# A change to a kernel

A Trainium2 kernel in Tile for eight cores. Each change is traced through the code before it is run; then its result is given, and at the end why.

## The inputs

From the reference program:

~~~python
kernel_name = 'mk_recurrent_d1_jaxref_r8_1856e0'
~~~

The reference program's inputs, by name, type and shape, before any split over the cores:

~~~text
L0_attn_x: bfloat16 [2, 1024, 512]
L0_attn_w_qkv: bfloat16 [1536, 512]
L0_attn_b_qkv: bfloat16 [1536]
L0_attn_w_out: bfloat16 [512, 512]
L0_attn_b_out: bfloat16 [512]
L0_ffn_w_gate: bfloat16 [8, 170, 64]
L0_ffn_w_up: bfloat16 [8, 170, 64]
L0_ffn_w_down: bfloat16 [8, 64, 170]
~~~

## The kernel

This version passes the check below.

~~~python
import numpy as np
import ml_dtypes
import concourse.bass as bass
import concourse.tile as tile
from concourse import mybir
from concourse.masks import make_identity
BF = mybir.dt.bfloat16
F32 = mybir.dt.float32
AF = mybir.ActivationFunctionType
ALU = mybir.AluOpType
AX = mybir.AxisListType
def input_shard_spec():
    return {"L0_attn_x": ("core_a", None, None)}
def _oct_struct():
    triples = [(1, 2, 3), (1, 4, 5), (1, 7, 6), (2, 4, 6), (2, 5, 7), (3, 4, 7), (3, 6, 5)]
    s = np.zeros((8, 8, 8), np.int64)
    s[0, 0, 0] = 1
    for i in range(1, 8):
        s[0, i, i] = 1
        s[i, 0, i] = 1
        s[i, i, 0] = -1
    for a, b, c in triples:
        for x, y, z in ((a, b, c), (b, c, a), (c, a, b)):
            s[x, y, z] = 1
            s[y, x, z] = -1
    return s
OCT = _oct_struct()
def _sign(i, k):
    return int(OCT[i ^ k, i, k])
def _tables():
    bf = ml_dtypes.bfloat16
    pos = np.arange(1024, dtype=np.float64)
    kal = np.zeros((4, 5, 4, 2, 1024), np.float32)
    qal = np.zeros((4, 5, 4, 2, 1024), np.float32)
    for r in range(4):
        for g in range(2):
            for j in range(4):
                v = (2.0 ** (-(8 * r + 2 * j + g + 1) / 4.0)) * pos
                a1 = v.astype(bf).astype(np.float64)
                a2 = (v - a1).astype(bf).astype(np.float64)
                a3 = (v - a1 - a2).astype(bf).astype(np.float64)
                kal[r, 0, j, g] = 1.0
                kal[r, 1, j, g] = a1
                kal[r, 2, j, g] = a2
                kal[r, 3, j, g] = a3
                kal[r, 4, j, g] = 1.0
                qal[r, 1:4, j, g] = 1.0
                qal[r, 4, j, g] = -v
    signs = np.zeros((128, 4), np.float32)
    for v, (s0, s1) in enumerate(((1, 1), (1, -1), (-1, 1), (-1, -1))):
        signs[:64, v] = s0
        signs[64:, v] = s1
    mk = np.zeros((128, 2, 128), np.float32)
    for p in range(128):
        mk[p, 0, p + 1 :] = -1e30
        mk[p, 1, :p] = -1e30
    return kal.astype(bf), qal.astype(bf), signs, mk.astype(bf)
VAR = {(1, 1): 0, (1, -1): 1, (-1, 1): 2, (-1, -1): 3}
def kernel(tc, ins, outs):
    nc = tc.nc
    x = ins["L0_attn_x"]
    wqkv = ins["L0_attn_w_qkv"]
    bqkv = ins["L0_attn_b_qkv"]
    wout = ins["L0_attn_w_out"]
    bout = ins["L0_attn_b_out"]
    wg, wu, wd = ins["L0_ffn_w_gate"], ins["L0_ffn_w_up"], ins["L0_ffn_w_down"]
    out = outs[0]
    kal_np, qal_np, signs_np, mk_np = _tables()
    t_kal = nc.inline_tensor(kal_np, name="t_kal")
    t_qal = nc.inline_tensor(qal_np, name="t_qal")
    t_signs = nc.inline_tensor(signs_np, name="t_signs")
    t_mk = nc.inline_tensor(mk_np, name="t_mk")
    groups = [list(range(8))]
    with (
        tc.sbuf_pool(name="const", bufs=1) as cp,
        tc.sbuf_pool(name="work", bufs=2) as wp,
        tc.sbuf_pool(name="pexp", bufs=6) as pp,
        tc.psum_pool(name="ps_s", bufs=3) as ps_s,
        tc.psum_pool(name="ps_st", bufs=2) as ps_st,
        tc.psum_pool(name="ps_o", bufs=1) as ps_o,
        tc.psum_pool(name="ps_m", bufs=2) as ps_m,
    ):
        pid = nc.sync.partition_id()
        r4 = pid % 4
        gpid = nc.gpsimd.partition_id()
        gr4 = gpid % 4
        tb4 = nc.tensor.partition_id() // 4 * 4
        xt = cp.tile([128, 8, 512], BF, name="xt")
        xv = x[0].rearrange("(t p) d -> p t d", p=128)
        nc.sync.dma_start(out=xt[:, 0:2], in_=xv[:, 0:2])
        nc.scalar.dma_start(out=xt[:, 2:4], in_=xv[:, 2:4])
        wq3 = cp.tile([128, 3, 512], BF, name="wq3")
        nc.sync.dma_start(
            out=wq3[:], in_=wqkv.rearrange("(k r) c -> r k c", k=3)[bass.ds(r4 * 128, 128)]
        )
        nc.scalar.dma_start(out=xt[:, 4:6], in_=xv[:, 4:6])
        nc.scalar.dma_start(out=xt[:, 6:8], in_=xv[:, 6:8])
        b3 = cp.tile([128, 3, 1], BF, name="b3")
        nc.sync.dma_start(
            out=b3[:], in_=bqkv.rearrange("(k r o) -> r k o", k=3, o=1)[bass.ds(r4 * 128, 128)]
        )
        mk = cp.tile([128, 2, 128], BF, name="mk")
        nc.sync.dma_start(out=mk[:], in_=t_mk[:])
        ident = cp.tile([128, 128], BF, name="ident")
        eps = cp.tile([128, 1], F32, name="eps")
        nc.gpsimd.memset(eps[:], 1e-5)
        warm = cp.tile([128, 1], F32, name="warm")
        nc.scalar.activation(warm[:], eps[:], AF.Sqrt)
        make_identity(nc, ident[:])
        kaug = cp.tile([128, 2, 1024], BF, name="kaug")
        nc.gpsimd.memset(kaug[:].rearrange("p g q -> p (g q)").bitcast(F32), 0.0)
        qp = cp.tile([128, 2, 4, 1024], BF, name="qp")
        nc.gpsimd.memset(qp[:].rearrange("p g j q -> p (g j q)").bitcast(F32), 0.0)
        nc.gpsimd.dma_start(
            out=kaug[0:20], in_=t_kal[bass.ds(gr4, 1)].rearrange("o r j g q -> (o r j) g q")
        )
        for j in range(4):
            nc.gpsimd.dma_start(
                out=qp[j : 17 + j : 4, :, j],
                in_=t_qal[bass.ds(gr4, 1)].rearrange("o r j g q -> (o r) j g q")[:, j],
            )
        wgu = cp.tile([85, 2, 2, 8, 64], BF, name="wgu")
        for m, w in enumerate((wg, wu)):
            for h in range(2):
                nc.scalar.dma_start(out=wgu[:, m, h], in_=w.rearrange("j (h p) d -> h p j d", h=2)[h])
        wdn = cp.tile([128, 4, 170], BF, name="wdn")
        nc.scalar.dma_start(out=wdn[:], in_=wd.rearrange("(t j) d o -> (j d) t o", j=2))
        signs = cp.tile([128, 4], F32, name="signs")
        nc.sync.dma_start(out=signs[:], in_=t_signs[:])
        wo = cp.tile([128, 4, 512], BF, name="wo")
        nc.sync.dma_start(out=wo[:], in_=wout.rearrange("(t p) c -> p t c", p=128))
        xo = cp.tile([128, 2, 512], BF, name="xo")
        for h in range(2):
            nc.sync.dma_start(out=xo[:, h], in_=x[0, bass.ds(512 * h + r4 * 128, 128), :])
        bo = cp.tile([128, 512], BF, name="bo")
        nc.gpsimd.memset(bo[:].bitcast(F32), 0.0)
        nc.sync.dma_start(out=bo[0:1, :], in_=bout.rearrange("(o c) -> o c", o=1))
        ones_f = cp.tile([128, 128], F32, name="ones_f")
        nc.gpsimd.memset(ones_f[:], 1.0)
        ones_r = cp.tile([128, 128], BF, name="ones_r")
        nc.gpsimd.memset(ones_r[:], 0.0)
        nc.gpsimd.memset(ones_r[0:1, :], 1.0)
        mt = cp.tile([128, 8, 2, 128], BF, name="mt")
        nc.gpsimd.memset(mt[:].rearrange("p t g c -> p (t g c)").bitcast(F32), 0.0)
        vv = cp.tile([128, 8, 8, 18], BF, name="vv")
        nc.gpsimd.memset(vv[:, :, :, 16:18], 1.0)
        zeros = cp.tile([128, 128], BF, name="zeros")
        nc.gpsimd.memset(zeros[:], 0.0)
        bias = cp.tile([128, 3], F32, name="bias")
        def st_tile(shape, dt):
            return ps_st.tile(shape, dt, name="st", tag="st")
        def s_tile(shape, dt):
            return ps_s.tile(shape, dt, name="s", tag="s")
        def m_tile(shape, dt):
            return ps_m.tile(shape, dt, name="m", tag="m")
        rr = [0]
        def h_tile(shape, dt):
            rr[0] ^= 1
            return (s_tile if rr[0] else st_tile)(shape, dt)
        mv = cp.tile([128, 8, 2], F32, name="mv")
        rstd = cp.tile([128, 8], F32, name="rstd")
        nmr = cp.tile([128, 8], F32, name="nmr")
        xn = cp.tile([128, 8, 512], BF, name="xn")
        xnT = cp.tile([128, 4, 1024], BF, name="xnT")
        xoT = cp.tile([128, 4, 4, 256], BF, name="xoT")
        def ln(ts, eng):
            for t in ts:
                st6 = wp.tile([128, 6], F32, name="st6", tag="st6", bufs=4)
                nc.vector.bn_stats(out=st6[:], in_=xt[:, t])
                nc.vector.bn_aggr(out=mv[:, t], in_=st6[:])
            a, b = ts[0], ts[-1] + 1
            sd = wp.tile([128, b - a], F32, name="sd", tag="sd")
            nc.scalar.activation(sd[:], mv[:, a:b, 1], AF.Sqrt, bias=eps[:])
            nc.vector.reciprocal(rstd[:, a:b], sd[:])
            nc.vector.scalar_tensor_tensor(
                out=nmr[:, a:b], in0=mv[:, a:b, 0], scalar=-1.0, in1=rstd[:, a:b], op0=ALU.mult, op1=ALU.mult
            )
            for t in ts:
                eng.tensor_scalar(
                    xn[:, t], xt[:, t], rstd[:, t : t + 1], nmr[:, t : t + 1], op0=ALU.mult, op1=ALU.add
                )
        def xT(t):
            ps = s_tile([128, 2, 4, 128], BF)
            for u in range(2):
                for c in range(4):
                    nc.tensor.transpose(ps[:, u, c], xn[:, t + u, 128 * c : 128 * c + 128], ident[:])
            return ps
        wqkT = cp.tile([128, 2, 4, 128], BF, name="wqkT")
        wvT = cp.tile([128, 4, 128], BF, name="wvT")
        perm = ident[:].rearrange("p (j g d) -> p g d j", j=4, g=2)
        for kind in (1, 0):
            ps = h_tile([128, 4, 128], F32)
            for c in range(4):
                nc.tensor.matmul(
                    ps[:, c].rearrange("p (g d j) -> p g d j", g=2, j=4), wq3[:, kind, 128 * c : 128 * c + 128], perm,
                    start=True, stop=True,
                )
            nc.scalar.copy(wqkT[:, kind], ps[:])
        permc = cp.tile([128, 128], BF, name="permc")
        nc.vector.tensor_copy(permc[:].rearrange("p (g d j) -> p g d j", g=2, j=4), perm)
        ps = h_tile([128, 2], F32)
        nc.tensor.matmul(ps[:], permc[:], b3[:, 0:2].rearrange("p k o -> p (k o)"), start=True, stop=True)
        nc.scalar.copy(bias[:, 0:2], ps[:])
        nc.gpsimd.tensor_copy(bias[:, 2:3], b3[:, 2])
        ps = h_tile([128, 4, 128], BF)
        for c in range(4):
            nc.tensor.transpose(ps[:, c], wq3[:, 2, 128 * c : 128 * c + 128], ident[:])
        nc.scalar.copy(wvT[:], ps[:])
        qd = cp.tile([128, 2, 1024], BF, name="qd")
        def proj(hf):
            cs = slice(512 * hf, 512 * hf + 512)
            for kind in (1, 0):
                ps = h_tile([128, 512], F32)
                for c in range(4):
                    nc.tensor.matmul(ps[:], wqkT[:, kind, c], xnT[:, c, cs], start=(c == 0), stop=(c == 3))
                for g in range(2):
                    gs = slice(64 * g, 64 * g + 64)
                    if kind == 1:
                        nc.scalar.activation(kaug[64:128, g, cs], ps[gs], AF.Identity, bias=bias[gs, 1:2])
                    else:
                        nc.vector.tensor_scalar(
                            qd[64:128, g, cs], ps[gs], bias[gs, 0:1], 0.25, op0=ALU.add, op1=ALU.mult
                        )
            for j in range(4):
                eng = (nc.sync, nc.gpsimd, nc.scalar, nc.sync)[j]
                eng.dma_start(out=qp[64 + j : 128 : 4, :, j, cs], in_=qd[64 + j : 128 : 4, :, cs])
            ps = h_tile([128, 4, 128], F32)
            for u in range(4):
                t = 4 * hf + u
                for c in range(4):
                    nc.tensor.matmul(
                        ps[:, u], xnT[:, c, 128 * t : 128 * t + 128], wvT[:, c], start=(c == 0), stop=(c == 3)
                    )
            nc.scalar.copy(
                vv[:, 4 * hf : 4 * hf + 4, :, 0:16], ps[:].rearrange("p u (h d) -> p u h d", h=8)
            )
        def turn(t, eng):
            ps = xT(t)
            eng(xnT[:, :, 128 * t : 128 * t + 256].rearrange("p c (u q) -> p u c q", u=2), ps[:])
        def own_dma(hf):
            nc.sync.dma_start(
                out=xoT[:, :, 0, 128 * hf : 128 * hf + 128], in_=xnT[:, :, bass.ds(512 * hf + r4 * 128, 128)]
            )
        sums = cp.tile([128, 3], F32, name="sums")
        nc.gpsimd.memset(sums[:], 0.0)
        junk = cp.tile([128, 1024], BF, name="junk")
        mean = cp.tile([128, 3], F32, name="mean")
        thr = cp.tile([128, 3], F32, name="thr")
        nthr = cp.tile([128, 3], F32, name="nthr")
        prod = cp.tile([128, 2], F32, name="prod")
        zhalf = prod[:, 1:2]
        tgu = cp.tile([85, 2, 2, 512], BF, name="tgu")
        wgu_f = wgu[:].rearrange("p m h j d -> p m h (j d)")
        tdn = cp.tile([128, 4, 170], BF, name="tdn")
        tT = cp.tile([128, 4, 2, 2, 170], BF, name="tT")
        aD = cp.tile([85, 2, 4, 512], BF, name="aD")
        woT = cp.tile([128, 4, 512], BF, name="woT")
        def ternary(dst, src, m, np_):
            tmp = wp.tile(list(src.shape), BF, name="tern", tag="tern")
            nc.vector.tensor_scalar(tmp[:], src, nthr[0:np_, m : m + 1], None, op0=ALU.is_lt)
            nc.vector.scalar_tensor_tensor(
                out=dst, in0=src, scalar=thr[0:np_, m : m + 1], in1=tmp[:], op0=ALU.is_gt, op1=ALU.subtract
            )
        def absums():
            for m in range(2):
                nc.scalar.activation(
                    junk[0:85], wgu[:, m].rearrange("p h j d -> p (h j d)"), AF.Abs, accum_out=sums[0:85, m : m + 1]
                )
            nc.scalar.activation(
                junk[:, 0:680], wdn[:].rearrange("p t o -> p (t o)"), AF.Abs, accum_out=sums[:, 2:3]
            )
        def scales():
            ps = m_tile([128, 3], F32)
            nc.tensor.matmul(ps[:], ones_f[:], sums[:], start=True, stop=True)
            nc.vector.tensor_scalar(mean[:], ps[:], 1.0 / 87040.0, None, op0=ALU.mult)
            nc.vector.tensor_scalar(thr[:], mean[:], 0.5, None, op0=ALU.mult)
            nc.vector.tensor_scalar(nthr[:], mean[:], -0.5, None, op0=ALU.mult)
            nc.vector.tensor_mul(prod[:, 0:1], mean[:, 0:1], mean[:, 1:2])
            nc.vector.scalar_tensor_tensor(
                out=prod[:, 1:2], in0=prod[:, 0:1], scalar=0.25, in1=mean[:, 2:3], op0=ALU.mult, op1=ALU.mult
            )
            for m in range(2):
                ternary(tgu[:, m], wgu_f[:, m], m, 85)
            ternary(tdn[:], wdn[:], 2, 128)
        def prep():
            for v in range(1, 4):
                nc.gpsimd.tensor_scalar(
                    xoT[:, :, v], xoT[:, :, 0], signs[:, v : v + 1], 1.0, op0=ALU.mult, op1=ALU.mult
                )
            for m in range(2):
                ps = m_tile([128, 4, 2, 86], BF)
                for jp in range(4):
                    for h in range(2):
                        nc.tensor.transpose(
                            ps[:, jp, h, 0:85], tgu[:, m, h, 128 * jp : 128 * jp + 128], ident[0:85, 0:85]
                        )
                nc.vector.tensor_copy(
                    tT[:, :, 0, m].rearrange("p j (h o) -> p j h o", h=2), ps[:, :, :, 0:85]
                )
                yield
            nc.sync.dma_start(out=tT[0:64, :, 1], in_=tT[64:128, :, 0])
            nc.sync.dma_start(out=tT[64:128, :, 1], in_=tT[0:64, :, 0])
            for c2 in range(2):
                ps = m_tile([128, 2, 4, 128], BF)
                for u in range(2):
                    c = 2 * c2 + u
                    for t in range(4):
                        nc.tensor.transpose(ps[:, u, t], wo[:, t, 128 * c : 128 * c + 128], ident[:])
                psf = ps[:].rearrange("p u t c -> p u (t c)")
                (nc.vector.tensor_copy if c2 == 0 else nc.scalar.copy)(woT[:, 2 * c2 : 2 * c2 + 2], psf)
                yield
            ps = m_tile([85, 2, 4, 128], BF)
            for h in range(2):
                for t in range(4):
                    nc.tensor.transpose(ps[:, h, t], tdn[:, t, 85 * h : 85 * h + 85], ident[:])
            psf = ps[:].rearrange("p h t c -> p h (t c)")
            nc.vector.tensor_copy(aD[:, :, 0], psf)
            nc.scalar.mul(aD[:, :, 1], psf, -1.0)
            nc.gpsimd.tensor_copy(aD[:, :, 2:4], aD[:, :, 0:2])
            yield
        ln([0, 1], nc.vector)
        turn(0, nc.vector.tensor_copy)
        ln([2, 3], nc.vector)
        turn(2, nc.scalar.copy)
        absums()
        proj(0)
        own_dma(0)
        ln([4, 5], nc.vector)
        ln([6, 7], nc.vector)
        nc.scalar.activation(warm[:], eps[:], AF.Exp)
        scales()
        turn(4, nc.vector.tensor_copy)
        turn(6, nc.scalar.copy)
        proj(1)
        own_dma(1)
        gout = cp.tile([128, 2, 512], F32, name="gout")
        hbs = [cp.tile([128, 8, 170], BF, name=f"hb{t}") for t in range(2)]
        hTs = [cp.tile([85, 16, 128], BF, name=f"hT{t}") for t in range(2)]
        def gate(tt, k):
            ps = m_tile([128, 2, 170], F32)
            for c in range(4):
                J = (2 * c) ^ k
                v = VAR[(_sign(2 * c, k), _sign(2 * c + 1, k))]
                nc.tensor.matmul(
                    ps[:], xoT[:, c, v, 128 * tt : 128 * tt + 128], tT[:, J // 2, J % 2],
                    start=(c == 0), stop=(c == 3),
                )
            th = wp.tile([128, 170], F32, name="th", tag="th")
            nc.scalar.activation(th[:], ps[:, 0], AF.Tanh, scale=thr[:, 0:1])
            gu = wp.tile([128, 2, 170], F32, name="gu", tag="gu")
            nc.scalar.copy(gu[:], ps[:])
            pr = wp.tile([128, 170], F32, name="pr", tag="pr")
            nc.gpsimd.tensor_mul(pr[:], gu[:, 0], gu[:, 1])
            pt_ = wp.tile([128, 170], F32, name="pt_", tag="pt_")
            nc.gpsimd.tensor_mul(pt_[:], pr[:], th[:])
            nc.gpsimd.tensor_add(hbs[tt][:, k], pt_[:], pr[:])
        def hturn(tt, q):
            ps = m_tile([85, 8, 128], BF)
            for u in range(8):
                nc.tensor.transpose(
                    ps[:, u], hbs[tt][:].rearrange("p k (h o) -> p (k h) o", h=2)[:, 8 * q + u], ident[:]
                )
            nc.vector.tensor_copy(hTs[tt][:, 8 * q : 8 * q + 8], ps[:])
        def down(tt, kk):
            ps = m_tile([128, 128], F32)
            n = 0
            for i in range(8):
                k0, k1 = 2 * kk, 2 * kk + 1
                j0, j1 = i ^ k0, i ^ k1
                b0 = j0 + (0 if _sign(i, k0) > 0 else 8)
                b1 = j1 + (0 if _sign(i, k1) > 0 else 8)
                while b1 < b0:
                    b1 += 16
                for h in range(2):
                    rhs = aD[:, h].rearrange("p s c -> p (s c)")
                    step = b1 - b0
                    rhs = rhs.rearrange("p (b d) -> p b d", d=64)[:, b0 : b1 + 1 : step]
                    nc.tensor.matmul(
                        ps[:].rearrange("p (a d) -> p a d", a=2), hTs[tt][:, 2 * i + h], rhs,
                        start=(n == 0), stop=(n == 15),
                    )
                    n += 1
            tz = wp.tile([128, 128], F32, name="tz", tag="tz")
            nc.scalar.activation(tz[:], ps[:], AF.Tanh, scale=zhalf)
            zc = wp.tile([128, 128], F32, name="zc", tag="zc")
            nc.scalar.mul(zc[:], ps[:], zhalf)
            nc.gpsimd.tensor_mul(tz[:], tz[:], zc[:])
            nc.gpsimd.tensor_add(gout[:, tt, 128 * kk : 128 * kk + 128], tz[:], zc[:])
        def ffn_pieces():
            A, B = 1, 0
            P = [(gate, A, k) for k in range(5)] + [(hturn, A, 0)] + [(gate, A, k) for k in range(5, 8)]
            P += [(gate, B, 0), (hturn, A, 1), (gate, B, 1)]
            P += [(down, A, 0), (gate, B, 2), (down, A, 1), (gate, B, 3), (down, A, 2), (gate, B, 4), (down, A, 3)]
            P += [(hturn, B, 0), (gate, B, 5), (gate, B, 6), (gate, B, 7)]
            P += [None, (hturn, B, 1), (down, B, 0), (down, B, 1), (down, B, 2), (down, B, 3)]
            return P
        osend = [cp.tile([128, 8, 128], BF, name=f"osend{h}") for h in range(2)]
        orecv = [cp.tile([128, 8, 128], BF, name=f"orecv{h}") for h in range(2)]
        def max_pieces(c):
            return [(u, ch, j) for u in range(2) for ch in range(1 if c < 2 else 2) for j in range(4)]
        def s_width(c, u, ch):
            return min(128 * (2 * c + u + 1) - 512 * ch, 512)
        def s_piece(c, g, u, ch, j):
            qt = 2 * c + u
            n = s_width(c, u, ch)
            ps = s_tile([128, 512], F32)
            nc.tensor.matmul(
                ps[:, 0:n], qp[:, g, j, 128 * qt : 128 * qt + 128], kaug[:, g, 512 * ch : 512 * ch + n],
                start=True, stop=128 * qt - 512 * ch >= n, skip_group_check=True,
            )
            return ps
        def s_mask(c, u, ch, ps):
            diag = 128 * (2 * c + u) - 512 * ch
            if diag < 512:
                nc.tensor.matmul(
                    ps[:, diag : diag + 128], ident[:], mk[:, 0], start=False, stop=True, skip_group_check=True
                )
        pms = {}
        def s_max(c, g, u, ch, j, ps):
            n = s_width(c, u, ch)
            qt = 2 * c + u
            if c < 2:
                nc.vector.tensor_reduce(
                    out=mt[:, qt, g, j : j + 1], in_=ps[:, 0:n], axis=AX.X, op=ALU.max, negate=True
                )
                return
            if (c, g) not in pms:
                pms[c, g] = wp.tile([128, 2, 4, 2], F32, name="pm", tag="pm")
            nc.vector.tensor_reduce(
                out=pms[c, g][:, u, j, ch : ch + 1], in_=ps[:, 0:n], axis=AX.X, op=ALU.max
            )
        def max_combine(c, g):
            if c >= 2:
                nc.vector.tensor_reduce(
                    out=mt[:, 2 * c : 2 * c + 2, g, 0:4],
                    in_=pms[c, g][:], axis=AX.X, op=ALU.max, negate=True,
                )
        def max_post(c, g):
            ps = m_tile([128, 2, 128], BF)
            for u in range(2):
                nc.tensor.transpose(ps[:, u], mt[:, 2 * c + u, g], ident[:])
            mr = wp.tile([4, 256], BF, name="mr", tag="mr")
            nc.vector.tensor_copy(mr[:], ps[0:4].rearrange("p u q -> p (u q)"))
            for j in range(4):
                eng = nc.sync if j % 2 == 0 else nc.gpsimd
                eng.dma_start(out=qp[j : j + 1, g, j, 256 * c : 256 * c + 256], in_=mr[j : j + 1])
        def st_unit(c, g, j, kp):
            ps = st_tile([128, 512], F32)
            for kk in range(2):
                kb = 2 * kp + kk
                q0 = 256 * c + (128 if (kp == c and kk == 1) else 0)
                n = 256 * (c + 1) - q0
                nc.tensor.matmul(
                    ps[:, 256 * kk : 256 * kk + n], kaug[:, g, 128 * kb : 128 * kb + 128],
                    qp[:, g, j, q0 : q0 + n], start=(kk == 0), stop=(kp < c), skip_group_check=True,
                )
            return ps
        def st_exp(c, g, j, kp, ps):
            w = 512 if kp < c else 384
            if kp == c:
                for kk in range(2):
                    nc.tensor.matmul(
                        ps[:, 256 * kk : 256 * kk + 128], ident[:], mk[:, 1], start=False, stop=True,
                        skip_group_check=True,
                    )
            pt = pp.tile([128, 512], BF, name="pt", tag="pt")
            nc.scalar.activation(pt[:, 0:w], ps[:, 0:w], AF.Exp)
            return pt
        def pv(c, g, j, kp, pt, ops):
            for kk in range(2):
                kb = 2 * kp + kk
                for u in range(1 if (kp == c and kk == 1) else 0, 2):
                    col = 256 * kk + (0 if (kp == c and kk == 1) else 128 * u)
                    nc.tensor.matmul(
                        ops[:, u, 2 * j + g, 0:17], pt[:, col : col + 128], vv[:, kb, 2 * j + g, 0:17],
                        start=False, stop=False, skip_group_check=True,
                    )
        def norm_chunk(c, ops):
            rc = wp.tile([128, 2, 8, 1], F32, name="rc", tag="rc")
            nc.vector.reciprocal(rc[:], ops[:, :, :, 16:17])
            on = wp.tile([128, 2, 8, 16], BF, name="on", tag="on")
            nc.vector.tensor_mul(on[:], ops[:, :, :, 0:16], rc[:].to_broadcast([128, 2, 8, 16]))
            return on
        def send_chunk(c, on):
            h, s = c // 2, 2 * (c % 2)
            ps = m_tile([128, 2, 128], BF)
            for u in range(2):
                nc.tensor.transpose(ps[:, u], on[:, u].rearrange("p h d -> p (h d)"), ident[:])
            nc.vector.tensor_scalar(osend[h][:, s : s + 2], ps[:], bias[:, 2:3], None, op0=ALU.add)
            nc.scalar.activation(osend[h][:, s + 4 : s + 6], ps[:], AF.Identity, bias=bias[:, 2:3])
        def exchange_half(h):
            with tc.collective(replica_groups=groups, shared_outs=[orecv[h][:]], sems=1) as cc:
                (recv,) = cc.sems
                inc = cc.remote_dma_broadcast_einops(
                    orecv[h][:], osend[h][:], remote_sem=recv, rearrange="R p S f -> S p R f"
                )
                cc.wait_inc(recv, inc, acquire=[orecv[h][:]])
        def finish_half(h, parts):
            n = 512 // parts
            for i in range(parts):
                cs = slice(n * i, n * i + n)
                ps = m_tile([128, n], F32)
                nc.tensor.matmul(ps[:], ones_r[:], bo[:, cs], start=True, stop=False)
                for R in range(4):
                    nc.tensor.matmul(
                        ps[:], orecv[h][:, bass.ds(tb4 + R, 1)].rearrange("p o f -> p (o f)"), woT[:, R, cs],
                        start=False, stop=(R == 3),
                    )
                sg = wp.tile([128, n], F32, name="sg", tag="sg")
                nc.vector.tensor_mul(sg[:], ps[:], gout[:, h, cs])
                yo = cp.tile([128, n], BF, name=f"yown{h}{i}")
                ya = cp.tile([128, 8, n], BF, name=f"yall{h}{i}")
                nc.vector.tensor_add(yo[:], sg[:], xo[:, h, cs])
                with tc.collective(replica_groups=groups, shared_outs=[ya[:]], sems=1) as cc:
                    (recv,) = cc.sems
                    inc = cc.remote_dma_broadcast_einops(ya[:], yo[:], remote_sem=recv, repeat="R p f -> S p R f")
                    cc.wait_inc(recv, inc, acquire=[ya[:]])
                for b in range(2):
                    eng = nc.sync if b == 0 else nc.scalar
                    eng.dma_start(
                        out=out[b, 512 * h : 512 * h + 512, cs].rearrange("(r p) d -> p r d", p=128),
                        in_=ya[:, 4 * b : 4 * b + 4],
                    )
        def fill_gen():
            yield from prep()
            for p in ffn_pieces():
                if p is not None:
                    p[0](*p[1:])
                yield
        order = (0, 2, 3, 1)
        steps = [(c, g) for c in order for g in range(2)]
        units = [(c, g, j, kp) for c, g in steps for kp in range(c + 1) for j in range(4)]
        pieces = [(c, g) + p for c, g in steps for p in max_pieces(c)]
        cum_u, cum_p = [0], [0]
        for c, g in steps:
            cum_u.append(cum_u[-1] + 4 * (c + 1))
            cum_p.append(cum_p[-1] + len(max_pieces(c)))
        LEAD = 3
        marks = [(max(cum_u[n] - LEAD, 0), cum_p[n + 1]) for n in range(len(steps))]
        n_piece = 0
        def piece_target(i):
            prev = (0, cum_p[1])
            for a, p in marks[1:]:
                if i < a:
                    return prev[1] + -(-(p - prev[1]) * (i - prev[0] + 1) // (a - prev[0]))
                prev = (a, p)
            return prev[1]
        def run_pieces(upto):
            nonlocal_piece = state["piece"]
            while nonlocal_piece < upto:
                c, g, u, ch, j = pieces[nonlocal_piece]
                ps = s_piece(c, g, u, ch, j)
                s_mask(c, u, ch, ps)
                s_max(c, g, u, ch, j, ps)
                if (u, ch, j) == max_pieces(c)[-1]:
                    max_combine(c, g)
                    max_post(c, g)
                nonlocal_piece += 1
            state["piece"] = nonlocal_piece
        state = {"piece": 0, "filled": 0}
        run_pieces(cum_p[1])
        fill = fill_gen()
        n_fill = 36
        opss = {}
        pend, sends = [], []
        def do_pv(c, g, j, kp, pt):
            if c not in opss:
                opss[c] = ps_o.tile([128, 2, 8, 17], F32, name="ops", tag="ops")
                nc.tensor.matmul(
                    opss[c][:].rearrange("p a b d -> p (a b d)"), zeros[:], bo[:, 0:272], start=True, stop=False,
                    skip_group_check=True,
                )
            pv(c, g, j, kp, pt, opss[c])
            if (g, j, kp) == (1, 3, c):
                sends.append((c, norm_chunk(c, opss[c])))
        def do_send():
            c, on = sends.pop(0)
            send_chunk(c, on)
            if c == 3:
                exchange_half(1)
            if c == 1:
                exchange_half(0)
        def unit_step(i, un):
            pt = st_exp(*un, st_unit(*un))
            run_pieces(piece_target(i))
            while sends:
                do_send()
            while pend:
                u, p = pend.pop(0)
                do_pv(*u, p)
            pend.append((un, pt))
            want = 2 * (i + 1) if i < 8 else 16 + (i - 7) * 20 // 50
            while state["filled"] < min(want, n_fill):
                next(fill, None)
                state["filled"] += 1
            if i == len(units) - 5:
                finish_half(1, 1)
        n_auto = len(units) - 14
        for i, un in enumerate(units[:n_auto]):
            unit_step(i, un)
        manual = tc.manual_schedule(engines={mybir.EngineType.PE})
        manual.__enter__()
        for i, un in enumerate(units[n_auto:]):
            unit_step(n_auto + i, un)
        for u, p in pend:
            do_pv(*u, p)
        while sends:
            do_send()
        finish_half(0, 2)
        manual.__exit__(None, None, None)
~~~

## The check

Each version is built for the chip and then run in the instruction-level simulator with its race detector on. The run must end, and the outputs must be finite and agree with the reference within bounds. A version can fail by a data race, a semaphore race, a deadlock, NaN or inf, wrong values, a read of memory that it has not written, or a refusal by the build. The simulator fills memory that was never written with NaN and refuses most reads of bytes that still belong to an earlier tile. Tile gives a tile its slot at its first write; tiles of one tag take their slots in the order in which the code first writes them, while other ready work may be reordered; a deadlock over slots is found when the kernel is built. The race detector takes semaphore waits and drains, with what follows from them, as order. Queue order serves between TensorE's matmuls and transposes, except in the row-tile case below; on another engine it does not order a compute instruction's write after an earlier compute instruction's read, whatever the distance. It also counts as data races, when nothing orders them, two engines on one PSUM bank and 32-partition quadrant, reads included; two matmuls from different row tiles of one tiling mode into one bank and quadrant; and two Pool instructions in which different Q7 cores both read or both write the same 16 partitions, the cores being counted from each operand's start partition. A wait on an engine's compute instruction covers its earlier compute instructions. Most reads of SBUF or PSUM bytes last written under another tensor's name are refused, padding included.

## Change 1, to the kernel above

~~~diff
--- before.py
+++ after.py
@@ -127,14 +127,6 @@
         nc.scalar.dma_start(out=wdn[:], in_=wd.rearrange("(t j) d o -> (j d) t o", j=2))
         signs = cp.tile([128, 4], F32, name="signs")
         nc.sync.dma_start(out=signs[:], in_=t_signs[:])
-        wo = cp.tile([128, 4, 512], BF, name="wo")
-        nc.sync.dma_start(out=wo[:], in_=wout.rearrange("(t p) c -> p t c", p=128))
-        xo = cp.tile([128, 2, 512], BF, name="xo")
-        for h in range(2):
-            nc.sync.dma_start(out=xo[:, h], in_=x[0, bass.ds(512 * h + r4 * 128, 128), :])
-        bo = cp.tile([128, 512], BF, name="bo")
-        nc.gpsimd.memset(bo[:].bitcast(F32), 0.0)
-        nc.sync.dma_start(out=bo[0:1, :], in_=bout.rearrange("(o c) -> o c", o=1))
         ones_f = cp.tile([128, 128], F32, name="ones_f")
         nc.gpsimd.memset(ones_f[:], 1.0)
         ones_r = cp.tile([128, 128], BF, name="ones_r")
@@ -325,9 +317,17 @@
         absums()
         proj(0)
         own_dma(0)
+        wo = cp.tile([128, 4, 512], BF, name="wo")
+        nc.sync.dma_start(out=wo[:], in_=wout.rearrange("(t p) c -> p t c", p=128))
+        xo = cp.tile([128, 2, 512], BF, name="xo")
+        for h in range(2):
+            nc.sync.dma_start(out=xo[:, h], in_=x[0, bass.ds(512 * h + r4 * 128, 128), :])
+        bo = cp.tile([128, 512], BF, name="bo")
+        nc.gpsimd.memset(bo[:].bitcast(F32), 0.0)
+        nc.sync.dma_start(out=bo[0:1, :], in_=bout.rearrange("(o c) -> o c", o=1))
         ln([4, 5], nc.vector)
         ln([6, 7], nc.vector)
-        nc.scalar.activation(warm[:], eps[:], AF.Exp)
+        nc.scalar.activation(warm[:], rstd[:, 7:8], AF.Exp)
         scales()
         turn(4, nc.vector.tensor_copy)
         turn(6, nc.scalar.copy)
@@ -441,9 +441,9 @@
                 nc.tensor.transpose(ps[:, u], mt[:, 2 * c + u, g], ident[:])
             mr = wp.tile([4, 256], BF, name="mr", tag="mr")
             nc.vector.tensor_copy(mr[:], ps[0:4].rearrange("p u q -> p (u q)"))
-            for j in range(4):
-                eng = nc.sync if j % 2 == 0 else nc.gpsimd
-                eng.dma_start(out=qp[j : j + 1, g, j, 256 * c : 256 * c + 256], in_=mr[j : j + 1])
+            nc.sync.dma_start(
+                out=qp[0:1, g, :, 256 * c : 256 * c + 256].rearrange("o j q -> j (o q)"), in_=mr[:]
+            )
         def st_unit(c, g, j, kp):
             ps = st_tile([128, 512], F32)
             for kk in range(2):
@@ -535,7 +535,7 @@
         for c, g in steps:
             cum_u.append(cum_u[-1] + 4 * (c + 1))
             cum_p.append(cum_p[-1] + len(max_pieces(c)))
-        LEAD = 3
+        LEAD = 6
         marks = [(max(cum_u[n] - LEAD, 0), cum_p[n + 1]) for n in range(len(steps))]
         n_piece = 0
         def piece_target(i):
@@ -593,7 +593,7 @@
             while state["filled"] < min(want, n_fill):
                 next(fill, None)
                 state["filled"] += 1
-            if i == len(units) - 5:
+            if i == len(units) - 8:
                 finish_half(1, 1)
         n_auto = len(units) - 14
         for i, un in enumerate(units[:n_auto]):
~~~

### Trace

1. The hunks in order.
 - The loads of `wo`, `xo` and `bo` (with its memset) leave the prologue.
 - They return after `own_dma(0)`. The Exp warm-up now reads `rstd[:, 7:8]` instead of `eps`.
 - `max_post`: four one-row DMAs into partition j of `qp[.., g, j, ..]` become one sync DMA into partition 0, all four j.
 - `LEAD` goes from 3 to 6, which moves score pieces and `max_post` earlier.
 - `finish_half(1, 1)` moves from i = len-5 to len-8. It uses tags m and sg, `orecv[1]`, `gout` and a collective.

2. Does any use of the moved names come before them? `turn`, `absums`, `proj(0)` and `own_dma(0)` read none of the three. `wo` is read in `prep`, which the generator first runs inside `unit_step`; `bo` in `do_pv` and `finish_half`; `xo` in `finish_half`. All are called later. `bo` is 512 bf16, 256 fp32 after the bitcast, so the memset covers it all before the DMA to row 0; both are tracked writes to one tile. Pool sizes do not change.

3. The warm-up: `rstd[:, 7:8]` is [128,1] fp32, written by `nc.vector.reciprocal(rstd[:, a:b], sd[:])` with a=6, b=8 in `ln([6, 7], ...)`, traced just before. Could Exp overflow? Only for rstd above about 88, a row deviation near 0.011; rstd is 1/sqrt(var+1e-5), and ordinary inputs give about 1. `warm` has no reader.

4. Does partition 0 carry the maximum correctly? kaug comes from `"o r j g q -> (o r j) g q"`, so partition 4r+j; partitions 0 to 3 are r=0, and `kal[r, 0, j, g] = 1.0`. Partition 0 is therefore 1.0 for every g and key. The old term was 1.0 * mr[j] from partition j, the new one 1.0 * mr[j] from partition 0. `qp[j:17+j:4, :, j]` puts the zero row `qal[r,0]` at partition j, and for j=1..3 partition 0 keeps the memset zero. So before `max_post` the scores are unaffected, and partitions 1 to 3 add nothing after it. The sum is the same.

5. The new access pattern: `qp[0:1, g, :, 256c:256c+256]` is [1,4,256] with steps 8192, 1024, 1. `"o j q -> j (o q)"` merges a count-1 dim and gives [4,256] with steps 1024, 1; `mr[:]` is [4,256] on four partitions. Does it break the partition rule? The Trainium skill's DMA page faults non-leading dims that step whole partitions and runs past the row. Here nothing leaves partition 0: for g=1, c=3 the last element is 4096+3072+1023 = 8191, inside the 8192-element row. The unusual part is a leading dim of 1024, less than a row. The SBUF page's exact-row rule is for compute engines; for such a leading DMA dim the Trainium skill does not say. By flat address each j lands in its own 1024 block. The doubt stays as risk.

6. Order round that DMA: the pieces of (c,g) read these qp columns before `max_post`, and `st_unit` reads them after it. All are accesses of tile `qp`, so semaphores are generated. Other (c,g) pieces use disjoint columns or the other g.

7. LEAD=6: the units are 4,4,12,12,16,16,8,8, so cum_u is 0,4,8,20,32,48,64,72,80. Marks: 0,0,2,14,26,42,58,66. For i=0, mark 1 has a=0, so prev moves on before any division; mark 2 divides by 2. At i=1 all of (2,0) is emitted, needed at 8. (1,1) is complete at i=65, needed at 72. The `pm` tiles come in sequence, each combined before the next key, within two slots.

8. `finish_half(1,1)` now runs at i=72. The last c=3 unit is 63; its pv is at i=64, its send and `exchange_half(1)` at i=65. So the exchange precedes the finish. gout[:,1] needs `down(A,3)`, the 24th fill step (5 prep plus 19); filled is past that by i=27, and at 34 by i=52. Does PE, fixed in order from i=66, wait on itself? The matmul waits for `orecv[1]`, whose sends on every core depend on PE work at i=65. No cycle. The m slot frees after the multiply by gout; send_chunk(1) comes later.

9. Weighing: arithmetic, order and schedule all hold. The riskiest access is the one-partition scatter of step 5, held by its in-row addresses and equal [4,256] shapes; a builder refusal of its leading dim is the remaining possibility. The forecast is a pass.

Verdict before the run: it passes the check (chance of passing: 77 in 100).

### Result

The version was refused by the build.

~~~text
ValueError: I-452: neuron-cc cannot compile the DMA traced at kernel.py:510. Its destination access pattern on qp_143 is [[1024, 4], [1, 256]] ([step, count] in elements, after Bass reshaped it to match the other side), starting at element 0. Dim 0 has a step of 1024, but dim 0 on SB visits partitions, which are 8192 elements apart in this tensor. To stay inside one partition, make that partition dim 0 with a count of 1 and put the steps in later dims, for example tile[p : p + 1, :].rearrange("o (a b) -> o a b", b=...). To visit several partitions, step a multiple of 8192 elements, or issue one DMA for each step of dim 0.
~~~

## Trying a fix

Step 5 named this spot and left it as a doubt: `"o j q -> j (o q)"` drops the count-1 partition dim, so `qp_143` gets [[1024, 4], [1, 256]], and dim 0 must step whole 8192-element rows. One DMA per j, each into `qp[0:1, g, j]`, keeps partition 0 and source rows `mr[j : j + 1]`.

~~~diff
--- before.py
+++ after.py
@@ -442,7 +442,6 @@
             mr = wp.tile([4, 256], BF, name="mr", tag="mr")
             nc.vector.tensor_copy(mr[:], ps[0:4].rearrange("p u q -> p (u q)"))
-            nc.sync.dma_start(
-                out=qp[0:1, g, :, 256 * c : 256 * c + 256].rearrange("o j q -> j (o q)"), in_=mr[:]
-            )
+            for j in range(4):
+                nc.sync.dma_start(out=qp[0:1, g, j, 256 * c : 256 * c + 256], in_=mr[j : j + 1])
         def st_unit(c, g, j, kp):
             ps = st_tile([128, 512], F32)
~~~

Each destination is now one partition and 256 contiguous elements, matching a [1, 256] source row, so no dim steps 1024 in the partition position. Row 0 of `kaug` is 1.0 for every key, so the scores stay right. The four writes touch disjoint columns. The risk left lies in what the refusal hid: `LEAD = 6` and the earlier `finish_half(1, 1)`, whose slots and order appear sound. A pass is likely. Chance of passing: 87 in 100.

The patched version passed the check.

The run confirms that the four single-row copies into partition 0 build and pass the check; the patched version was not run on a chip. The patch cures the fault and adds no explicit wait. It gives up the merged DMA, while partition 0 as the place of all four maxima stays. `LEAD = 6`, the moved loads and the earlier `finish_half(1, 1)` passed with it, but no run tested any of them alone.

## Why change 1 failed

The deciding rule is the message's: dim 0 of a DMA's SBUF side visits partitions, so here its step must be a whole number of rows, even when every flat address lies in one row. The Trainium skill's DMA page agrees that the partition comes from dim 0 alone. Before the change, each copy wrote `qp[j : j + 1, g, j, ...]`, whose dim 0 has a count of 1, so no step from one partition to another arose.

On a chip. The build refuses this version, so no program exists and nothing reaches a chip.

The trace in hindsight. Step 5 went wrong. It derived the right numbers, "[4,256] with steps 1024, 1", and a row of 8192, and saw that the leading dim was "less than a row", then leaned on "By flat address each j lands in its own 1024 block". That takes a DMA's SBUF pattern for flat addresses, and so does "Here nothing leaves partition 0": with j in dim 0, the pattern asks for four partitions. The DMA page's rule on dim 0, set beside 1024 against 8192, already showed a step that reaches no partition, so the case was not open as the step held. Leaving the case as "risk" let step 9 count the in-row addresses and equal shapes as support, though it did name a builder refusal of the leading dim as what remained.

Step 4's arithmetic holds: partitions 0 to 3 of `kaug` are 1.0, and the patched version still relies on partition 0. Step 7's marks 0, 0, 2, 14, 26, 42, 58, 66 recount correctly, as do step 8's units 64, 65 and 72.

To carry over. When the access pattern on an SBUF side of a DMA is rearranged, above all where the count-1 partition dim is folded away, write out the resulting [step, count] list and compare dim 0's step with the tensor's row length in elements; where dim 0 has a count above 1, a step of less than a row, starting at element 0 as here, is refused by the build.
